# A change to a kernel

A Trainium2 kernel in raw Bass. Each change is traced through the code before it is run; then its result is given, and at the end why.

## The inputs

The reference program's inputs, by name, type and shape:

~~~text
L0_attn_x: float32 [2, 1024, 128]
L0_attn_time_mix_k: float32 [1, 1, 128]
L0_attn_time_mix_v: float32 [1, 1, 128]
L0_attn_time_mix_r: float32 [1, 1, 128]
L0_attn_time_decay: float32 [128]
L0_attn_time_first: float32 [128]
L0_attn_Wk: float32 [128, 128]
L0_attn_Wv: float32 [128, 128]
L0_attn_Wr: float32 [128, 128]
L0_attn_Wo: float32 [128, 128]
L0_ffn_Ws: float32 [128, 8]
L0_ffn_bs: float32 [8]
L0_ffn_Wg: float32 [8, 128, 344]
L0_ffn_Wu: float32 [8, 128, 344]
L0_ffn_Wd: float32 [8, 344, 128]
L1_attn_Wq: float32 [128, 128]
L1_attn_Wk: float32 [128, 128]
L1_attn_Wv: float32 [128, 128]
L1_attn_Wg: float32 [128, 128]
L1_attn_Wo: float32 [128, 128]
L1_attn_gn_w: float32 [128]
L1_attn_gn_b: float32 [128]
L1_ffn_rw1: float32 [128, 128]
L1_ffn_rb1: float32 [128]
L1_ffn_rw2: float32 [128, 8]
L1_ffn_rb2: float32 [8]
L1_ffn_we1: float32 [8, 128, 512]
L1_ffn_be1: float32 [8, 512]
L1_ffn_we2: float32 [8, 512, 128]
L1_ffn_be2: float32 [8, 128]
~~~

## The kernel

This version passes the check below. Parts that the changes do not touch are left out, as marked.

~~~python
from contextlib import ExitStack
import numpy as np
import concourse.bass as bass
from concourse import mybir
F32 = mybir.dt.float32
F32R = mybir.dt.float32r
BF16 = mybir.dt.bfloat16
I32 = mybir.dt.int32
ALU = mybir.AluOpType
ACT = mybir.ActivationFunctionType
AX = mybir.AxisListType
P = 128
NB, S = 2, 1024
T = NB * S
NT = S // P
HALF = 512
NH = S // HALF
HT = HALF // P
E, K = 8, 2
# ... lines 20 to 22 left out
WE = [W0, W1]
# ... lines 24 to 27 left out
GRP = 4
NSB = GRP * -(-(K * S // P + E - 1) // GRP)
NS = NB * NSB
NG = NS // GRP
BODY = 2 * GRP
# ... lines 33 to 40 stand in the diff
NCH = S // P
EPS = 1e-5
BETWEEN = [(4, 1, {"sum": 2, "square": 3, "var": 4, "tr": NCH - 2}),
           (5, 0, {"square": 0, "var": 0, "tr": 1, "z": 2, "logits": 3, "pick": 4, "count": 4, "slots": 5, "tanh": 5})]
RSQRT_MAGIC = float(0x5F3759DF)
MIX, DECAY, FIRST, RB1 = 0, 3, 4, 5
WS = 6
BS = WS + 2 * E
NCOL = BS + 2 * E
K_ID, K_BLOCK, K_GQ, K_GK = (P * i for i in range(4))
K_TIE = 4 * P
K_SEG = K_TIE + E * E
# ... lines 53 to 56 left out
K_QUAD = K_G128 + 1
K_PART = K_QUAD + 4
NCONST = K_PART + 3
B_TRI, B_ONE, B_SEL = 0, P, 2 * P
NBC = B_SEL + E * P
M_MIX, M_O, M_QK, M_VG, M_RO, M_R1 = 0, 3 * P, 4 * P, 8 * P, 10 * P, 11 * P
NSQ = 12 * P
NBIAS = F1 + P
class Steps:
    def __init__(self, sem, names):
        self.sem, self.names = sem, list(names)
    def done(self, rnd, name):
        return rnd * len(self.names) + (self.names.index(name) + 1)
# ... lines 70 to 77 left out
def build_block(nc, x_in, w0_in, w1_in, cols_in, sq_in, gn_in, const_in, bconst_in, bias_in, rope_in, decay_in, out):
    ctx = ExitStack()
    with ctx:
        def sb(name, shape, dt=F32):
            return ctx.enter_context(nc.sbuf_tensor(name, shape, dt))
        def sem(name):
            return ctx.enter_context(nc.semaphore(name))
        xs_dram = [nc.dram_tensor(f"slots_in{b}", [NSB * P, P], F32).ap() for b in range(NB)]
# ... lines 86 to 88 left out
        colv = sb("colv", [P, NCOL])
        sq = sb("sq", [P, NSQ])
        const = sb("const", [P, NCONST])
        bconst = sb("bconst", [P, NBC], BF16)
        bparts = sb("bparts", [P, NBIAS], BF16)
# ... lines 94 to 101 left out
        beats = sb("beats", [P, 2, NT * E * E])
# ... lines 103 to 125 left out
        ys = sb("ys", [P, 2, GRP, P])
# ... lines 127 to 133 left out
            cursor[0] += n
            assert cursor[0] <= AR
            return heads(ap, *shape) if len(shape) > 1 else ap
# ... lines 137 to 143 stand in the diff
        rw_pp, rw_aa, rw_bb = (carve(1 + S) for _ in range(3))
        rw_ex = carve(NH, 4, HALF)
        rw_th = zT[:]
        rw_t = carve(HALF)
        rw_w = carve(6, P)
        rw_v = carve(5)
# ... lines 150 to 155 left out
        r_qm = heads(beats[:, 0, :], 4, P)
# ... lines 157 to 160 left out
        r_osq = beats[:, 1, :]
        r_st = carve(3, HT * H)
        r_mean = carve(HT * H)
        bank = [ctx.enter_context(nc.psum_tensor(f"bank{i}", [P, HALF], F32)) for i in range(8)]
        up = bank[0:4]
        hT = bank[4:6]
        xT = bank[6]
        ybank = bank[7]
        ntr = bank[5:7]
# ... lines 170 to 184 stand in the diff
        added = sem("added")
        mixed = sem("mixed")
        split_hi = sem("split_hi")
# ... lines 188 to 194 stand in the diff
        NM_ACT = Steps(sem("nm_act"), [f"{s}{i}" for s in ("sq", "xnT") for i in range(NH)])
        ROUTE = ["lg", "gt", "eq", "tie", "beat", "rank", "sel", "pick0", "pick1", "picked", "two", "gap",
                 "cnt", "pre", "sum", "tile127", "tiles_i", "tiles", "end", "start", "before", "base", "slot", "mine",
                 "pos", "idx", "ended", "owner", "te", "w0", "w1"]
        RT_PE = [Steps(sem("rt0_pe"), ["logits", "count"]), Steps(sem("rt1_pe"), ["z0", "z1", "logits", "count"])]
        RT_ACT = [Steps(sem("rt0_act"), ["tanh"]), Steps(sem("rt1_act"), ["z0", "z1", "tanh"])]
        RT_DVE = [Steps(sem("rt0_dve"), ROUTE), Steps(sem("rt1_dve"), ["res0", "res1"] + ROUTE)]
        ADDS = ["a0"] + [s for t in range(1, NT) for s in (f"a{t}", f"b{t - 1}")] + [f"b{NT - 1}"]
        ADD_DVE = Steps(sem("add_dve"), ADDS)
        ADD_POOL = Steps(sem("add_pool"), [f"{n}{s}_{i}" for i in range(NH) for n in "mx" for s in range(K)])
# ... lines 205 to 220 left out
        RW_SET = Steps(sem("rw_set"), [f"omm{i}" for i in range(3)] + [f"w{i}" for i in range(6)]
                       + ["neg", "pp0", "aa0", "bb0"])
        RW_EXP = Steps(sem("rw_exp"), ["exp"])
        RW_EXPS = Steps(sem("rw_exps"), [f"exp{i}" for i in range(NH)])
# ... lines 225 to 231 stand in the diff
                          ("kv", "aa", "bb", "n1", "n2", "num")]
                       + [f"{s}{i}" for i in range(NH) for s in ("rec", "wkv", "rwkv")] + [f"x{i}" for i in range(NH)])
        RE_PE = Steps(sem("re_pe"), ["proj0", "tr0", "proj1"]
                      + [s for c in range(NCH) for s in
                         [s for q in range(4) for s in [f"sc{c}_{q}"] + ([f"out{c - 1}_{q}"] if c else [])]
                         + [f"cross{c}", f"kv{c}"]
                         + ([f"tr{c + 1}"] if c + 1 < NCH else []) + ([f"proj{c + 2}"] if c + 2 < NCH else [])]
                      + [f"out{NCH - 1}_{q}" for q in range(4)])
        RO_PE = Steps(sem("ro_pe"), [s for i in range(NH) for s in (f"oT{i}", f"o{i}")])
        KT = [f"kT{{0}}_{q}" for q in range(4)] + ["qgT{0}"]
        RE_ACT = Steps(sem("re_act"), ["v0", "gate0"] + [s.format(0) for s in KT] + ["v1", "gate1"]
# ... lines 243 to 247 left out
        RO_ACT = Steps(sem("ro_act"), ["oc1", "sq1"] + [f"oT{i}" for i in range(NH)])
        GN = [["sum", "cen"], ["var", "eps", "guess"] + NEWTON, ["norm", "gw"], ["gb", "og"]]
        ROPE = ["t1_", "t2_", "qk", "qg", "kg"]
        RE_DVE = Steps(sem("re_dve"), [f"{s}0" for s in ROPE] + ["qm0"]
# ... lines 252 to 256 left out
        RO_DVE = Steps(sem("ro_dve"), [n + "_1" for part in GN for n in part] + [f"x{i}" for i in range(NH)])
# ... lines 258 to 261 left out
        def w_part(k, e, lo):
            own = w[:, 2 * e * WE[k]:2 * (e + 1) * WE[k]]
            down = own[:, 2 * WD[k]:].rearrange("p (c s d) -> p c s d", c=CH[k], s=2)[:, :, lo, :]
            return own[:, lo * WD[k]:(lo + 1) * WD[k]], down
        def w_raw(k, e):
            own = stage[k][:, e, :]
            return own[:, 0:WD[k]], heads(own[:, WD[k]:], CH[k], P)
        def group(slots, q):
            b, g = divmod(q, NG // NB)
            return slots[b].rearrange("(j p) d -> p j d", p=P)[:, g * GRP:(g + 1) * GRP, :]
# ... lines 272 to 280 left out
        def norm_views(f, b, i):
            rows = slice(b * NT + i * HT, b * NT + (i + 1) * HT)
            return (xn[:, norm_slot(f, b), i * HT:(i + 1) * HT, :], x[:, rows, :],
# ... lines 284 to 286 left out
        def expert_loop(eng, first, body, rest):
            first()
# ... lines 289 to 292 left out
            rest()
        @block.sync
        def _(sp):
# ... lines 296 to 313 stand in the diff
                for q in range(NG + 4):
                    if q >= 4:
                        i = q - 4
                        sp.wait_ge(ex.y_copied, GRP // 2 * (vq + i + 1) + 1)
                        sp.dma_start(group(ys_dram, i), ys[:, i % 2, :, :]).then_inc(ex.st_ys[i % 2], 16)
                    if q < NG:
                        sp.wait_ge(scattered, NB * n + q // (NG // NB) + 1)
                        if q >= 2:
                            sp.wait_ge(ex.xT_ready, vq + q - 1)
                        sp.dma_start(xs[:, q % 2, :, :], group(xs_dram, q)).then_inc(ld_xs[q % 2], 16)
            experts(0)
            sp.wait_ge(mixed, NB)
            for e in range(E):
                sp.dma_start(stage[1][:, e, :], w1_in[e, :, :]).then_inc(ld_w[e], 16)
# ... lines 328 to 330 left out
            for b in range(NB):
                sp.wait_ge(added, NB * SUB[5] + b + 1)
                sp.dma_start(out[:, b * NT:(b + 1) * NT, :], x[:, b * NT:(b + 1) * NT, :]).then_inc(st_out, 16)
            sp.wait_ge(st_out, 16 * NB)
        @block.tensor
        def _(pe):
# ... lines 337 to 339 left out
            def after(steps, rnd, name):
                pe.wait_ge(steps.sem, steps.done(rnd, name))
            def norm(f, b):
                for i in range(NH):
                    norm_half(f, b, i, ntr[i])
            def norm_half(f, b, i, to):
                after(NORM, norm_round(f, b), f"xn{i}")
                for t in range(HT):
                    last = nc.tensor.transpose(to[:, t * P:(t + 1) * P], xn[:, norm_slot(f, b), i * HT + t, :], ident)
                last.then_inc(NM_PE.sem, 1)
            def route(f, b):
                route_logits(f, b)
                route_count(f, b, rbank)
            def route_logits(f, b):
                if KIND[f] == 1:
                    after(NM_ACT, norm_round(f, b), f"xnT{NH - 1}")
                    for i in range(NH):
                        route_hidden(f, b, i, zbank[i])
                route_scores(f, b, rbank)
# ... lines 359 to 361 left out
            def route_scores(f, b, to):
# ... lines 363 to 365 left out
                src = (xnT[:, 1:1 + S], zT)[k]
                for t in range(NT):
                    if k == 1 and t % HT == 0:
                        after(RT_ACT[1], CALL[f] * NB + b, f"z{t // HT}")
                    last = mm(to[:, t * E:(t + 1) * E], src[:, t * P:(t + 1) * P],
                              colv[:, WS + k * E:WS + (k + 1) * E], start=True, stop=True)
                last.then_inc(RT_PE[k].sem, 1)
            def route_count(f, b, to):
                k = KIND[f]
                after(RT_DVE[k], CALL[f] * NB + b, "sel")
                mm(to[:, 64:128], bconst[:, B_TRI:B_TRI + P], sel[:], start=True, stop=True)
                mm(to[:, 128:192], bconst[:, B_ONE:B_ONE + P], sel[:], start=True, stop=True).then_inc(RT_PE[k].sem, 1)
            def experts(f):
# ... lines 379 to 385 left out
                def transpose_in(q, i, passes):
                    pe.wait_ge(ld_xs[i], 16 * (SUB[f] * NR + passes))
                    for t in range(GRP):
                        last = nc.tensor.transpose(xT[:, t * P:(t + 1) * P], xs[:, i, t, :], ident)
                    last.then_inc(ex.xT_ready, 1)
                def project_up(j, i, e, q):
# ... lines 392 to 406 left out
                    for po, s in parts:
                        last = mm(po, lo, w_of(k, e, s, n), start=False, stop=True)
                    last.then_inc(ex.up_ready, 1)
                def transpose_h(j, i):
                    pe.wait_ge(ex.h_done, v0 + (j + 1 + 2))
                    pe.wait_ge(ex.lo_ready, v0 + (j + 1))
                    for c in range(ch):
                        last = nc.tensor.transpose(hT[i % 2][:, c * P:(c + 1) * P], h[:, i % 2, c * P:(c + 1) * P], ident)
                    last.then_inc(ex.hT_ready, 1)
                def project_down(j, i, e, pair):
# ... lines 417 to 421 left out
                    for c in range(ch):
# ... lines 423 to 425 left out
                        last = mm(y[:, 0:P], lo, w_of(k, e, s, P), start=False, stop=(c == ch - 1), skip_group_check=True)
                    if k == 1:
                        last = mm(y[:, 0:P], bconst[:, bass.ds(e * P + B_SEL, P)], bparts[:, F1:NBIAS], start=False, stop=True,
                                  skip_group_check=True)
                    last.then_inc(ex.down_done, 1)
                def first():
                    after(RT_DVE[k], CALL[f] * NB + NB - 1, "te")
                    if CALL[f] == 0:
                        pe.wait_ge(split_lo, 2 * (k + 1) * E)
# ... lines 435 to 451 left out
                            transpose_in(q + 1, 0, r + 2)
                def rest():
                    transpose_h(NS - 1, BODY - 1)
# ... lines 455 to 463 stand in the diff
                        elif b and s == "r":
                            after(RW_ACT, b - 1, f"th{i}")
                        elif b:
                            after(RW_DVE, b - 1, f"n2{i}")
                        po = bank[first + i][:]
                        mm(po, rw_w[:, 2 * j, :], xnT[:, 1 + i * HALF:1 + (i + 1) * HALF], start=True, stop=False)
                        mm(po, rw_w[:, 2 * j + 1, :], xnT[:, i * HALF:(i + 1) * HALF], start=False, stop=True)\
                            .then_inc(RW_PE.sem, 1)
            def rwkv_out(b):
                for i in range(NH):
                    after(RW_DVE, b, f"rwkv{i}")
                    for t in range(HT):
                        last = mm(bank[6 + i][:, t * P:(t + 1) * P], rw_ex[:, i, 0, t * P:(t + 1) * P], sq[:, M_O:M_O + P],
                                  start=True, stop=True)
                    last.then_inc(RW_OUT.sem, 1)
            o = bank[7]
            def project(b, c):
# ... lines 481 to 487 left out
                mm(bank[1][:, 0:2 * P], xt, sq[:, M_VG:M_VG + 2 * P], start=True, stop=True).then_inc(RE_PE.sem, 1)
            def transpose(b, c):
                after(RE_DVE, b, f"kg{c}")
                for j, src in enumerate((r_qk[:, c % 2, 0:P], r_qk[:, c % 2, P:2 * P], r_qkg[:, c % 2, 0:P])):
                    last = nc.tensor.transpose(bank[2][:, j * P:(j + 1) * P], src, ident)
                last.then_inc(RE_PE.sem, 1)
            def within(b, c, q):
                after(RE_DVE, b, f"A{c}_{q}")
                for hd in range(4 * q, 4 * q + 4):
                    at = (c % HT) * P + hd * DH
                    last = mm(o[:, at:at + DH], r_A[:, c % 2, hd * P:(hd + 1) * P],
                              r_v[:, c % 3, hd * DH:(hd + 1) * DH],
                              start=False, stop=(hd == H - 1), skip_group_check=True)
                last.then_inc(RE_PE.sem, 1)
# ... lines 502 to 549 left out
            def between_left(b, c):
# ... lines 551 to 558 left out
                if c == at.get("count"):
                    after(RT_DVE[1], v, "pre")
            def retention_end(b):
                for i in range(NH):
                    after(RE_DVE if i == 0 else RO_DVE, b, f"og_{i}")
                    for t in range(HT):
                        last = nc.tensor.transpose(bank[3][:, t * P:(t + 1) * P], r_og[:, i, t * P:(t + 1) * P], ident)
                    last.then_inc(RO_PE.sem, 1)
                    after(RO_ACT, b, f"oT{i}")
                    for t in range(HT):
                        last = mm(bank[5 + i][:, t * P:(t + 1) * P], r_ogT[:, i, t * P:(t + 1) * P], sq[:, M_RO:M_RO + P],
                                  start=True, stop=True)
                    last.then_inc(RO_PE.sem, 1)
                after(RO_DVE, b, f"x{NH - 1}")
# ... lines 573 to 590 stand in the diff
            rwkv_out(1)
            after(RW_DVE, 1, f"x{NH - 1}")
            norm(2, 1)
            route(2, 1)
            experts(2)
            for b in range(NB):
                norm(3, b)
                route(3, b)
            experts(3)
            norm(4, 0)
# ... lines 601 to 606 left out
            norm(5, 1)
            route(5, 1)
            experts(5)
        @block.scalar
        def _(act):
            def after(steps, rnd, name):
                act.wait_ge(steps.sem, steps.done(rnd, name))
            def run(dst, src, func, steps, **kw):
                nc.scalar.activation(dst, src, func, **kw).then_inc(steps.sem, 1)
            def split_weights(k, es):
                for e in es:
                    act.wait_ge(ld_w[e], 16 * (k + 1))
                    for dst, src in zip(w_part(k, e, 0), w_raw(k, e)):
                        nc.scalar.activation(dst, src, ACT.Copy).then_inc(split_hi, 1)
            def norm(f, b):
                norm_squares(f, b)
                norm_copy(f, b)
# ... lines 624 to 634 left out
            def route(f, b):
                route_hidden(f, b)
                route_weights(f, b)
# ... lines 638 to 644 left out
            def route_weights(f, b):
                k = KIND[f]
                v = CALL[f] * NB + b
                after(RT_DVE[k], v, "gap")
                run(gap[:, 1, :], gap[:, 0, :], ACT.Tanh, RT_ACT[k], scale=0.5)
            def experts(f):
# ... lines 651 to 671 left out
                def first():
# ... lines 673 to 736 left out
            def between(b, c):
# ... lines 738 to 745 left out
                if c == at.get("tanh"):
                    route_weights(f_next, b_next)
            def retention_end(b):
                square(b, 1)
                for i in range(NH):
# ... lines 751 to 764 stand in the diff
            rwkv_gate(0)
            norm(1, 1)
            rwkv_gate(1)
# ... lines 768 to 771 left out
            route(2, 0)
            norm(2, 1)
            route(2, 1)
# ... lines 775 to 783 stand in the diff
            experts(3)
            norm_copy(4, 0)
            retention_start(0)
# ... lines 787 to 791 left out
            norm(5, 1)
            route(5, 1)
            experts(5)
        @block.gpsimd
        def _(pool):
# ... lines 797 to 809 stand in the diff
                            .then_inc(scatter, 16)
                pool.wait_ge(scatter, 16 * K * NT * (NB * SUB[f] + b + 1))
                pool.sem_inc(scattered, 1)
            def gather_row(f, b):
                n = NB * SUB[f] + b
                for i in range(2):
                    pool.wait_ge(EX[KIND[f]].st_ys[i], 16 * (CALL[f] * NG // 2 + (b + 1) * NG // NB // 2 + 1))
# ... lines 817 to 821 left out
            def add(f, b):
                n, v = NB * SUB[f] + b, POOL_ADDS.index((f, b))
                after(RT_DVE[KIND[f]], CALL[f] * NB + b, "w1")
                if KIND[f] == 1:
                    after(RT_DVE[1], CALL[f] * NB + b, "res1")
                for i in range(NH):
                    tiles_of = slice(i * HT, (i + 1) * HT)
                    _, row, _, _, _, _ = norm_views(f, b, i)
                    for t in range(i * HT, (i + 1) * HT):
                        pool.wait_ge(gathered[t], 16 * K * (n + 1))
                    for s in range(K):
                        y = yg[:, s, tiles_of, :]
                        nc.gpsimd.tensor_tensor(y, y, per_token(cw[:, b, s, tiles_of]), ALU.mult).then_inc(ADD_POOL.sem, 1)
                    for s in range(K):
                        after(ADD_POOL, v, f"x0_{i}" if s else f"m1_{i}")
                        nc.gpsimd.tensor_tensor(row, row, yg[:, s, tiles_of, :], ALU.add).then_inc(ADD_POOL.sem, 1)
                after(ADD_POOL, v, f"x1_{NH - 1}")
                pool.sem_inc(added, 1)
            def norm(f, b):
                n = norm_round(f, b)
                var, y, t = (stat[:, a, :] for a in range(1, 4))
                def step(ins):
                    ins.then_inc(NORM.sem, 1)
                last = "guess"
                for i in range(3):
                    after(NORM, n, last)
                    step(nc.gpsimd.tensor_tensor(t, y, y, ALU.mult))
                    after(NORM, n, f"newton{i}a")
                    step(nc.gpsimd.tensor_tensor(t, t, var, ALU.mult))
                    after(NORM, n, f"newton{i}b")
                    step(nc.gpsimd.tensor_scalar(t, t, -0.5, 1.5, ALU.mult, ALU.add))
                    after(NORM, n, f"newton{i}c")
                    step(nc.gpsimd.tensor_tensor(y, y, t, ALU.mult))
                    last = f"newton{i}d"
                after(NORM, n, last)
                for i in range(NH):
                    dst, _, _, _, root, _ = norm_views(f, b, i)
                    step(nc.gpsimd.tensor_tensor(dst, dst, per_token(root), ALU.mult))
            def rwkv_denominators(b):
                for i in range(NH):
                    den, e1, e2 = (rw_ex[:, i, a, :] for a in range(1, 4))
                    after(RW_DVE, b, f"bb{i}")
# ... lines 864 to 879 stand in the diff
            add(2, 0)
            gather_row(2, 1)
# ... lines 882 to 887 left out
            norm(4, 1)
            norm(5, 0)
# ... lines 890 to 895 left out
        def _(dve):
            V = nc.vector
            def after(steps, rnd, name):
                dve.wait_ge(steps.sem, steps.done(rnd, name))
            def split_weights(k, es):
                for e in es:
                    for i, (dst, src, hi) in enumerate(zip(w_part(k, e, 1), w_raw(k, e), w_part(k, e, 0))):
                        dve.wait_ge(split_hi, 2 * (k * E + e) + i + 1)
                        V.tensor_tensor(dst, src, hi.bitcast(F32), ALU.subtract).then_inc(split_lo, 1)
# ... lines 905 to 907 left out
            def newton(steps, r, var, y, t, tag=""):
                last = "guess"
                for i in range(3):
# ... lines 911 to 916 left out
                    last = f"newton{i}d"
                after(steps, r, last + tag)
            def norm(f, b):
                norm_centred(f, b)
                norm_vars(f, b)
                norm_scaled(f, b)
# ... lines 923 to 927 left out
            def norm_scaled(f, b):
                norm_root(f, b)
                for i in range(NH):
                    norm_scale(f, b, i)
# ... lines 932 to 934 left out
            def norm_centre(f, b, i):
# ... lines 936 to 941 left out
                dst, src, total, _, _, _ = norm_views(f, b, i)
                V.scalar_tensor_tensor(dst, per_token(total), -1.0 / P, src, ALU.mult, ALU.add).then_inc(NORM.sem, 1)
            def norm_root(f, b):
                newton(NORM, norm_round(f, b), stat[:, 1, :], stat[:, 2, :], stat[:, 3, :])
            def norm_scale(f, b, i):
                after(NORM, norm_round(f, b), f"newton2d")
                dst, _, _, _, y, _ = norm_views(f, b, i)
                V.tensor_tensor(dst, dst, per_token(y), ALU.mult).then_inc(NORM.sem, 1)
            def norm_sum(f, b, i):
# ... lines 951 to 956 left out
                V.tensor_reduce(total, src, AX.X, ALU.add).then_inc(NORM.sem, 1)
# ... lines 958 to 966 left out
            def route(f, b):
                route_pick(f, b, rbank)
                route_slots(f, b, rbank)
                route_part(f, b, rbank, "weights")
            def route_pick(f, b, src):
                if KIND[f] == 1:
                    route_part(f, b, src, "res0")
                    route_part(f, b, src, "res1")
                for part in ("gt", "eq", "tie", "beat", "rank", "sel"):
                    route_part(f, b, src, part)
                route_part(f, b, src, "two")
            def route_slots(f, b, src):
                for part in ("cnt", "tiles", "end", "slot", "idx", "te"):
                    route_part(f, b, src, part)
# ... lines 981 to 989 left out
            def route_part(f, b, src, part):
# ... lines 991 to 996 left out
                def step(ins):
                    ins.then_inc(R.sem, 1)
# ... lines 999 to 1084 left out
            def experts(f):
# ... lines 1086 to 1088 left out
                def split_x(q, i):
                    dve.wait_ge(ex.xhi_ready, vq + (q + 1))
                    V.tensor_tensor(xT_lo[:, i, :], xT[:], xT_hi[:, i, :].bitcast(F32), ALU.subtract).then_inc(ex.xlo_ready, 1)
# ... lines 1092 to 1096 left out
                def split_h(j, i):
                    dve.wait_ge(ex.hi_ready, v0 + (j + 1))
                    V.tensor_tensor(hT_lo[:, i % HR, 0:ch * P], hT[i % 2][:, 0:ch * P], hT_hi[:, i % HR, 0:ch * P].bitcast(F32),
                                    ALU.subtract).then_inc(ex.lo_ready, 1)
# ... lines 1101 to 1107 left out
                def first():
# ... lines 1109 to 1127 left out
                expert_loop(dve, first, body, rest)
            def add_experts(f, b):
                n, v = NB * SUB[f] + b, DVE_ADDS.index((f, b))
                def add(s, t):
                    row = x[:, b * NT + t, :]
                    V.scalar_tensor_tensor(row, yg[:, s, t, :], cw[:, b, s, t:t + 1], row, ALU.mult, ALU.add)\
                        .then_inc(ADD_DVE.sem, 1)
                for t in range(NT):
                    dve.wait_ge(gathered[t], 16 * K * (n + 1))
                    add(0, t)
                    if t:
                        after(ADD_DVE, v, f"a{t - 1}")
                        add(1, t - 1)
                after(ADD_DVE, v, f"a{NT - 1}")
# ... lines 1142 to 1162 stand in the diff
            def rwkv_step(ins):
                ins.then_inc(RW_DVE.sem, 1)
            def rwkv_exponents(b, i):
                step = rwkv_step
# ... lines 1167 to 1172 stand in the diff
                    after(RW_DVE, b, f"e2{i - 1}")
                step(V.tensor_tensor_scan(pp1, w.to_broadcast([P, HALF]), k, start, ALU.add, ALU.max))
                after(RW_DVE, b, f"pp{i}")
                step(V.scalar_tensor_tensor(e1b, pp0, w, pp1, ALU.add, ALU.subtract))
                step(V.tensor_tensor(e2b, k, pp1, ALU.subtract))
                step(V.scalar_tensor_tensor(rw_t, k, u, pp0, ALU.add, ALU.max))
                after(RW_DVE, b, f"p{i}")
                step(V.tensor_tensor(e1, pp0, rw_t, ALU.subtract))
                step(V.scalar_tensor_tensor(e2, k, u, rw_t, ALU.add, ALU.subtract))
            def rwkv_sums(b, i):
                step = rwkv_step
                e1b, e2b, e1, e2 = (rw_ex[:, i, a, :] for a in range(4))
                num = e1b
                v = bank[2 + i][:]
                aa0, aa1, aa_start = rwkv_halves(rw_aa, i)
                _, bb1, bb_start = rwkv_halves(rw_bb, i)
                after(RW_EXPS, b, f"exp{i}")
                after(RW_PE, b, f"v{i}")
                after(RW_DVE, b, f"num{i - 1}" if i else f"e2{NH - 1}")
                step(V.tensor_tensor(rw_t, e2b, v, ALU.mult))
                after(RW_DVE, b, f"kv{i}")
                step(V.tensor_tensor_scan(aa1, e1b, rw_t, aa_start, ALU.mult, ALU.add))
                step(V.tensor_tensor_scan(bb1, e1b, e2b, bb_start, ALU.mult, ALU.add))
                after(RW_DVE, b, f"bb{i}")
                step(V.tensor_tensor(num, e1, aa0, ALU.mult))
                step(V.tensor_tensor(rw_t, e2, v, ALU.mult))
                after(RW_DVE, b, f"n2{i}")
                step(V.tensor_tensor(num, num, rw_t, ALU.add))
# ... lines 1201 to 1213 stand in the diff
                after(RW_DVE, b, f"wkv{i}")
                after(RW_ACT, b, f"th{i}")
                step(V.scalar_tensor_tensor(wkv, rw_th[:, i * HALF:(i + 1) * HALF], 1.0, wkv, ALU.add, ALU.mult))
            def rwkv_add(b):
                step = rwkv_step
                for i in range(NH):
                    after(RW_OUT, b, f"o{i}")
                    rows = slice(b * NT + i * HT, b * NT + (i + 1) * HT)
                    step(V.scalar_tensor_tensor(x[:, rows, :], heads(bank[6 + i][:], HT, P), 0.5, x[:, rows, :],
                                                ALU.mult, ALU.add))
                after(RW_DVE, b, f"x{NH - 1}")
                dve.sem_inc(mixed, 1)
            def re_step(ins):
                ins.then_inc(RE_DVE.sem, 1)
            def rotate(b, c):
                step = re_step
                after(RE_PE, b, f"proj{c}")
                for i, dst in enumerate((r_t1, r_t2)):
                    table = rope[:, i, c, :].unsqueeze(1).to_broadcast([P, 2 * H, DH])
                    step(V.tensor_tensor(heads(dst, 2 * H, DH), heads(bank[0][:, i * 2 * P:(i + 1) * 2 * P], 2 * H, DH),
# ... lines 1234 to 1238 left out
                step(V.tensor_tensor(qkg[:, 0:P], qk[:, 0:P], const[:, K_GQ:K_GQ + P], ALU.mult))
                step(V.tensor_tensor(qkg[:, P:2 * P], qk[:, P:2 * P], const[:, K_GK:K_GK + P], ALU.mult))
# ... lines 1241 to 1244 left out
            def head_norm(b, i, part):
# ... lines 1246 to 1249 left out
                def step(ins):
                    ins.then_inc(D.sem, 1)
# ... lines 1252 to 1291 left out
            def retention(b):
                step = re_step
                for c in range(NCH):
# ... lines 1295 to 1306 left out
                    step(V.scalar_tensor_tensor(r_S, r_S, const[:, K_G128:K_G128 + 1], r_kv, ALU.mult, ALU.add))
# ... lines 1308 to 1315 left out
            def retention_end(b):
                for i in range(NH):
                    after(RO_PE, b, f"o{i}")
                    rows = slice(b * NT + i * HT, b * NT + (i + 1) * HT)
                    V.tensor_tensor(x[:, rows, :], x[:, rows, :], heads(bank[5 + i][:], HT, P), ALU.add)\
# ... lines 1321 to 1387 stand in the diff
            experts(3)
            norm_scaled(4, 0)
            dve.wait_ge(ld_ret, 16 * 3)
# ... lines 1391 to 1398 left out
            route_part(5, 0, ntr[1], "weights")
# ... lines 1400 to 1404 left out
def constants():
# ... lines 1406 to 1409 left out
    const = np.zeros((P, NCONST), f32)
# ... lines 1411 to 1415 left out
    const[:, K_SEG:K_SEG + E * NT] = np.tile(np.arange(NT) > 0, E)
# ... lines 1417 to 1422 left out
    bconst = np.zeros((P, NBC), f32)
# ... lines 1424 to 1465 left out
    const, bconst, decay, rope = constants()
# ... lines 1467 to 1475 left out
~~~

## The check

Each version is built for the chip and then run in the instruction-level simulator with its race detector on. The run must end, and the outputs must be finite and agree with the reference within bounds. A version can fail by a data race, a semaphore race, a deadlock, NaN or inf, wrong values, a read of memory that it has not written, or a refusal by the build. The simulator fills memory that was never written with NaN and refuses most reads of bytes that still belong to an earlier tile.

## Change 1, to the kernel above

~~~diff
--- before.py
+++ after.py
@@ -33,8 +33,8 @@
 NR = NS // BODY
 NEXT = {0: 1, 2: 3, 3: 4}
 AHEAD = {"sum": 3, "centre": 4, "square": 5, "var": 6}
-POOL_ADDS = [(0, 0), (0, 1), (2, 0), (3, 0), (3, 1), (5, 0)]
-DVE_ADDS = [(2, 1), (5, 1)]
+POOL_ADDS = [(0, 0), (2, 0), (3, 0), (3, 1), (5, 0)]
+DVE_ADDS = [(0, 1), (2, 1), (5, 1)]
 HR = 4
 LAG = 3
 H, DH = 16, 8
@@ -137,7 +137,7 @@
         stage = [carve(E, W0)]
         start = yg[:, :, :, :].rearrange("p a b c -> p (a b c)")
         bconst_raw, bias_raw = start[:, 0:NBC], start[:, NBC:NBC + NBIAS]
-        bias_part = beats[:, 0, 0:NBIAS // 2].bitcast(BF16)
+        bias_part = start[:, 0:NBIAS // 2].bitcast(BF16)
         cursor[0] = 0
         stage.append(carve(E, W1))
         cursor[0] = 0
@@ -170,15 +170,18 @@
         rbank = bank[4]
         zbank = bank[0:2]
         score = bank[3:7]
-        ld_x = sem("ld_x")
-        ld_small = sem("ld_small")
+        ld_x = [sem(f"ld_x{b}") for b in range(NB)]
+        ld_const = sem("ld_const")
+        ld_bconst = sem("ld_bconst")
+        ld_bias = sem("ld_bias")
+        ld_sq = sem("ld_sq")
         ld_ret = sem("ld_ret")
         ld_w = [sem(f"ld_w{e}") for e in range(E)]
         ld_xs = [sem(f"ld_xs{i}") for i in range(2)]
         st_out = sem("st_out")
         zero_made = sem("zero_made")
         zero_kept = sem("zero_kept")
-        st_zero = sem("st_zero")
+        st_zero = [sem(f"st_zero{b}") for b in range(NB)]
         scatter = sem("scatter")
         scattered = sem("scattered")
         gathered = [sem(f"gathered{t}") for t in range(NT)]
@@ -188,7 +191,7 @@
         split_lo = sem("split_lo")
         ret_zero = sem("ret_zero")
         NEWTON = [f"newton{i}{s}" for i in range(3) for s in "abcd"]
-        SET_DVE = Steps(sem("set_dve"), ["bconst", "p1", "r1", "b1", "p2", "r2", "b2", "p3", "b3"])
+        SETUP = Steps(sem("setup"), ["bconst", "p1", "r1", "b1", "p2", "r2", "m2", "b2", "p3", "m3", "b3"])
         NORM = Steps(sem("nm_dve"), [f"{s}{i}" for s in ("sum", "cen", "var") for i in range(NH)]
                    + ["eps", "guess"] + NEWTON + [f"xn{i}" for i in range(NH)])
         NM_PE = Steps(sem("nm_pe"), [f"tr{i}" for i in range(NH)])
@@ -225,7 +228,6 @@
         RW_PE = Steps(sem("rw_pe"), [f"{s}{i}" for s in "krv" for i in range(NH)])
         RW_OUT = Steps(sem("rw_out"), [f"o{i}" for i in range(NH)])
         RW_POOL = Steps(sem("rw_pool"), [f"{s}{i}" for i in range(NH) for s in ("d1", "den")])
-        RW_DEN = Steps(sem("rw_den"), RW_POOL.names)
         RW_ACT = Steps(sem("rw_act"), [f"th{i}" for i in range(NH)])
         RW_DVE = Steps(sem("rw_dve"), [f"{s}{i}" for i in range(NH) for s in ("pp", "e1b", "e2b", "p", "e1", "e2")]
                        + [f"{s}{i}" for i in range(NH) for s in
@@ -296,18 +298,27 @@
             for k in range(2):
                 for i in range(2):
                     sp.sem_inc(EX[k].st_ys[i], 16)
-            sp.dma_start(x[:, :, :], x_in).then_inc(ld_x, 16)
-            for dst, src in ((const, const_in), (colv, cols_in), (bconst_raw, bconst_in), (bias_raw, bias_in),
-                             (sq, sq_in)):
-                sp.dma_start(dst[:, :], src).then_inc(ld_small, 16)
+            def load_x(b):
+                rows = slice(b * NT, (b + 1) * NT)
+                sp.dma_start(x[:, rows, :], x_in[:, rows, :]).then_inc(ld_x[b], 16)
+            def zero(b):
+                for q in range(b * NG // NB, (b + 1) * NG // NB):
+                    sp.dma_start(group(xs_dram, q), ys[:, q % 2, :, :]).then_inc(st_zero[b], 16)
+            load_x(0)
+            sp.dma_start(const[:, :], const_in).then_inc(ld_const, 16)
+            sp.dma_start(colv[:, :], cols_in).then_inc(ld_const, 16)
+            sp.dma_start(bconst_raw, bconst_in).then_inc(ld_bconst, 16)
+            load_x(1)
+            sp.dma_start(bias_raw, bias_in).then_inc(ld_bias, 16)
+            sp.wait_ge(zero_made, 1)
+            zero(0)
             for e in range(E):
                 sp.dma_start(stage[0][:, e, :], w0_in[e, :, :]).then_inc(ld_w[e], 16)
+            zero(1)
+            sp.dma_start(sq[:, :], sq_in).then_inc(ld_sq, 16)
             sp.dma_start(gn[:], gn_in).then_inc(ld_ret, 16)
             sp.dma_start(decay[:], decay_in).then_inc(ld_ret, 16)
             sp.dma_start(rope[:, :, :, :], rope_in).then_inc(ld_ret, 16)
-            sp.wait_ge(zero_made, 1)
-            for q in range(NG):
-                sp.dma_start(group(xs_dram, q), ys[:, q % 2, :, :]).then_inc(st_zero, 16)
             def experts(f):
                 k = KIND[f]
                 ex, vq, n = EX[k], CALL[f] * NG, SUB[f]
@@ -455,9 +466,9 @@
                     for i in range(LAG):
                         project_down(NS - LAG + i, BODY - LAG + i, owner_of(BODY - LAG + i), (NS - LAG + i) // 2)
                 expert_loop(pe, first, body, rest)
-            def rwkv_in(b):
+            def rwkv_in(b, which):
                 after(NM_ACT, norm_round(1, b), f"xnT{NH - 1}")
-                for s, j, first in (("k", 0, 0), ("r", 2, 4), ("v", 1, 2)):
+                for s, j, first in which:
                     for i in range(NH):
                         if b and s == "k":
                             after(RW_DVE, b - 1, f"e2{i}")
@@ -573,18 +584,24 @@
             for k in range(2):
                 pe.sem_inc(EX[k].hT_ready, 2)
                 pe.sem_inc(EX[k].down_done, HR)
-            pe.wait_ge(ld_small, 16 * 5)
-            for b in range(NB):
-                norm(0, b)
-                route(0, b)
+            pe.wait_ge(ld_const, 16 * 2)
+            norm(0, 0)
+            route_logits(0, 0)
+            norm(0, 1)
+            after(SETUP, 0, "bconst")
+            route_count(0, 0, rbank)
+            after(RT_DVE[0], 0, "pre")
+            route(0, 1)
             experts(0)
             norm(1, 0)
             after(RW_SET, 0, "bb0")
-            rwkv_in(0)
+            keys, others = [("k", 0, 0)], [("r", 2, 4), ("v", 1, 2)]
+            rwkv_in(0, keys + others)
             after(RW_ACT, 0, f"th{NH - 1}")
             norm(1, 1)
-            rwkv_in(1)
+            rwkv_in(1, keys)
             rwkv_out(0)
+            rwkv_in(1, others)
             after(RW_ACT, 1, f"th{NH - 1}")
             norm(2, 0)
             route(2, 0)
@@ -751,14 +768,15 @@
                     after(RO_PE, b, f"oT{i}")
                     run(r_ogT[:, i, :], bank[3][:], ACT.Copy, RO_ACT)
             act.sem_inc(EX[1].h_done, 2)
-            act.wait_ge(ld_small, 16 * 5)
+            act.wait_ge(ld_const, 16 * 2)
             for b in range(NB):
                 norm(0, b)
-                route(0, b)
+            for b in range(NB):
                 split_weights(0, range(b * E // NB, (b + 1) * E // NB))
+                route_weights(0, b)
+            act.wait_ge(split_lo, 2 * E)
+            nc.scalar.activation(rw_v[:, 3:4], colv[:, DECAY:DECAY + 1], ACT.Exp).then_inc(RW_EXP.sem, 1)
             experts(0)
-            after(RW_SET, 0, "omm2")
-            nc.scalar.activation(rw_v[:, 3:4], colv[:, DECAY:DECAY + 1], ACT.Exp).then_inc(RW_EXP.sem, 1)
             norm_copy(1, 0)
             rwkv_exp(0, 0)
             rwkv_exp(0, 1)
@@ -775,9 +793,9 @@
             experts(2)
             act.wait_ge(EX[0].down_done, 2 * NS + HR)
             norm_copy(3, 0)
-            split_weights(1, range(E // 2))
+            split_weights(1, range(E // 4))
             route_hidden(3, 0)
-            split_weights(1, range(E // 2, E))
+            split_weights(1, range(E // 4, E))
             route_weights(3, 0)
             norm(3, 1)
             route(3, 1)
@@ -797,13 +815,55 @@
             nc.gpsimd.memset(ys[:, :, :, :], 0.0).then_inc(zero_made, 1)
             nc.gpsimd.memset(xnT[:, 0:1], 0.0).then_inc(zero_kept, 1)
             nc.gpsimd.memset(h[:, :, :], 0.0).then_inc(zero_kept, 1)
-            pool.wait_ge(st_zero, 16 * NG)
             def after(steps, rnd, name):
                 pool.wait_ge(steps.sem, steps.done(rnd, name))
+            def bias_setup():
+                def step(ins):
+                    ins.then_inc(SETUP.sem, 1)
+                pool.wait_ge(ld_bconst, 16)
+                step(nc.gpsimd.tensor_copy(bconst[:], bconst_raw))
+                pool.wait_ge(ld_const, 16 * 2)
+                pool.wait_ge(ld_bias, 16)
+                last = "bconst"
+                for i in range(3):
+                    after(SETUP, 0, last)
+                    step(nc.gpsimd.tensor_copy(bias_part, bias_raw))
+                    after(SETUP, 0, f"p{i + 1}")
+                    if i < 2:
+                        step(nc.gpsimd.tensor_tensor(bias_raw, bias_raw, bias_part, ALU.subtract))
+                        after(SETUP, 0, f"r{i + 1}")
+                    own = const[:, K_PART + i:K_PART + i + 1]
+                    if i == 0:
+                        step(nc.gpsimd.tensor_scalar(bparts[:], bias_part, own, None, ALU.mult))
+                    else:
+                        step(nc.gpsimd.tensor_scalar(bias_part, bias_part, own, None, ALU.mult))
+                        after(SETUP, 0, f"m{i + 1}")
+                        step(nc.gpsimd.tensor_tensor(bparts[:], bparts[:], bias_part, ALU.add))
+                    last = f"b{i + 1}"
+                after(SETUP, 0, last)
+            def rwkv_setup():
+                def step(ins):
+                    ins.then_inc(RW_SET.sem, 1)
+                pool.wait_ge(split_lo, 2 * E)
+                pool.wait_ge(ld_sq, 16)
+                for j in range(3):
+                    step(nc.gpsimd.tensor_scalar(rw_v[:, j:j + 1], colv[:, MIX + j:MIX + j + 1], -1.0, 1.0, ALU.mult, ALU.add))
+                after(RW_SET, 0, "omm2")
+                for j in range(3):
+                    w = sq[:, M_MIX + j * P:M_MIX + (j + 1) * P]
+                    step(nc.gpsimd.tensor_scalar(rw_w[:, 2 * j, :], w, colv[:, MIX + j:MIX + j + 1], None, ALU.mult))
+                    step(nc.gpsimd.tensor_scalar(rw_w[:, 2 * j + 1, :], w, rw_v[:, j:j + 1], None, ALU.mult))
+                after(RW_EXP, 0, "exp")
+                step(nc.gpsimd.tensor_scalar(rw_v[:, 4:5], rw_v[:, 3:4], -1.0, None, ALU.mult))
+                for buf, value in ((rw_pp, -1e30), (rw_aa, 0.0), (rw_bb, 0.0)):
+                    step(nc.gpsimd.memset(buf[:, 0:1], value))
+                after(RW_SET, 0, "bb0")
             def offset(b, s, t):
                 return bass.IndirectOffsetOnAxis(idx[:, b, s * NT + t:s * NT + t + 1], 0)
             def scatter_row(f, b):
                 after(RT_DVE[KIND[f]], CALL[f] * NB + b, "idx")
+                if f == 0:
+                    pool.wait_ge(st_zero[b], 16 * NG // NB)
                 for s in range(K):
                     for t in range(NT):
                         pool.indirect_dma_start(xs_dram[b], offset(b, s, t), xn[:, norm_slot(f, b), t, :], None)\
@@ -864,16 +924,16 @@
                     nc.gpsimd.tensor_tensor(den, e1, rw_bb[:, i * HALF:(i + 1) * HALF], ALU.mult).then_inc(RW_POOL.sem, 1)
                     after(RW_POOL, b, f"d1{i}")
                     nc.gpsimd.tensor_tensor(den, den, e2, ALU.add).then_inc(RW_POOL.sem, 1)
+            bias_setup()
             scatter_row(0, 0)
             scatter_row(0, 1)
+            rwkv_setup()
             gather_row(0, 0)
             add(0, 0)
-            norm(1, 0)
             gather_row(0, 1)
-            add(0, 1)
             rwkv_denominators(0)
-            norm(1, 1)
             norm(2, 0)
+            rwkv_denominators(1)
             scatter_row(2, 0)
             scatter_row(2, 1)
             gather_row(2, 0)
@@ -1142,21 +1202,6 @@
                 add(1, NT - 1)
                 after(ADD_DVE, v, f"b{NT - 1}")
                 dve.sem_inc(added, 1)
-            def rwkv_setup():
-                def step(ins):
-                    ins.then_inc(RW_SET.sem, 1)
-                for j in range(3):
-                    step(V.tensor_scalar(rw_v[:, j:j + 1], colv[:, MIX + j:MIX + j + 1], -1.0, 1.0, ALU.mult, ALU.add))
-                after(RW_SET, 0, "omm2")
-                for j in range(3):
-                    w = sq[:, M_MIX + j * P:M_MIX + (j + 1) * P]
-                    step(V.tensor_scalar(rw_w[:, 2 * j, :], w, colv[:, MIX + j:MIX + j + 1], None, ALU.mult))
-                    step(V.tensor_scalar(rw_w[:, 2 * j + 1, :], w, rw_v[:, j:j + 1], None, ALU.mult))
-                after(RW_EXP, 0, "exp")
-                step(V.tensor_scalar(rw_v[:, 4:5], rw_v[:, 3:4], -1.0, None, ALU.mult))
-                for buf, value in ((rw_pp, -1e30), (rw_aa, 0.0), (rw_bb, 0.0)):
-                    step(V.memset(buf[:, 0:1], value))
-                after(RW_SET, 0, "bb0")
             def rwkv_halves(buf, i):
                 s = i * HALF
                 return buf[:, s:s + HALF], buf[:, s + 1:s + 1 + HALF], buf[:, s:s + 1]
@@ -1167,6 +1212,7 @@
                 w, u = rw_v[:, 4:5], colv[:, FIRST:FIRST + 1]
                 e1b, e2b, e1, e2 = (rw_ex[:, i, a, :] for a in range(4))
                 k = bank[i][:]
+                after(RW_SET, 0, "bb0")
                 pp0, pp1, start = rwkv_halves(rw_pp, i)
                 after(RW_PE, b, f"k{i}")
                 if i:
@@ -1201,13 +1247,7 @@
             def rwkv_out(b, i):
                 step = rwkv_step
                 wkv, den, e1, e2 = (rw_ex[:, i, a, :] for a in range(4))
-                if b:
-                    V.tensor_tensor(den, e1, rwkv_halves(rw_bb, i)[0], ALU.mult).then_inc(RW_DEN.sem, 1)
-                    after(RW_DEN, 0, f"d1{i}")
-                    V.tensor_tensor(den, den, e2, ALU.add).then_inc(RW_DEN.sem, 1)
-                    after(RW_DEN, 0, f"den{i}")
-                else:
-                    after(RW_POOL, 0, f"den{i}")
+                after(RW_POOL, b, f"den{i}")
                 step(V.reciprocal(den, den))
                 after(RW_DVE, b, f"rec{i}")
                 step(V.tensor_tensor(wkv, wkv, den, ALU.mult))
@@ -1321,67 +1361,54 @@
                         .then_inc(RO_DVE.sem, 1)
                 after(RO_DVE, b, f"x{NH - 1}")
                 dve.sem_inc(mixed, 1)
-            def bias_setup():
-                def step(ins):
-                    ins.then_inc(SET_DVE.sem, 1)
-                step(V.tensor_copy(bconst[:], bconst_raw))
-                last = None
-                for i in range(3):
-                    if last:
-                        after(SET_DVE, 0, last)
-                    step(V.tensor_copy(bias_part, bias_raw))
-                    after(SET_DVE, 0, f"p{i + 1}")
-                    if i < 2:
-                        step(V.tensor_tensor(bias_raw, bias_raw, bias_part, ALU.subtract))
-                        last = f"b{i + 1}"
-                    own = const[:, K_PART + i:K_PART + i + 1]
-                    if i == 0:
-                        step(V.tensor_scalar(bparts[:], bias_part, own, None, ALU.mult))
-                    else:
-                        step(V.scalar_tensor_tensor(bparts[:], bias_part, own, bparts[:], ALU.mult, ALU.add))
-                after(SET_DVE, 0, "b3")
             dve.sem_inc(EX[0].h_done, 2)
             for k in range(2):
                 dve.sem_inc(EX[k].lo_ready, 2)
                 dve.sem_inc(EX[k].y_copied, 1)
-            dve.wait_ge(ld_x, 16)
-            dve.wait_ge(ld_small, 16 * 5)
-            bias_setup()
+            dve.wait_ge(ld_const, 16 * 2)
             dve.wait_ge(zero_kept, 2)
             for b in range(NB):
+                dve.wait_ge(ld_x[b], 16)
                 norm(0, b)
-                route(0, b)
+            for b in range(NB):
+                route_pick(0, b, rbank)
+                route_slots(0, b, rbank)
                 split_weights(0, range(b * E // NB, (b + 1) * E // NB))
+                route_part(0, b, rbank, "weights")
             experts(0)
-            rwkv_setup()
+            norm_scaled(1, 0)
             for i in range(NH):
                 rwkv_exponents(0, i)
             for i in range(NH):
                 rwkv_sums(0, i)
+            add_experts(0, 1)
             norm_centred(1, 1)
             rwkv_out(0, 0)
             norm_vars(1, 1)
+            norm_scaled(1, 1)
             rwkv_out(0, 1)
+            rwkv_exponents(1, 0)
+            rwkv_exponents(1, 1)
             rwkv_add(0)
             norm_centred(2, 0)
-            rwkv_exponents(1, 0)
+            rwkv_sums(1, 0)
             norm_vars(2, 0)
-            rwkv_exponents(1, 1)
+            rwkv_sums(1, 1)
             route_pick(2, 0, rbank)
-            rwkv_sums(1, 0)
+            rwkv_out(1, 0)
             route_slots(2, 0, rbank)
-            rwkv_sums(1, 1)
+            rwkv_out(1, 1)
             route_part(2, 0, rbank, "weights")
-            rwkv_out(1, 0)
-            rwkv_out(1, 1)
             rwkv_add(1)
             norm(2, 1)
             route(2, 1)
             experts(2)
             norm_scaled(3, 0)
-            split_weights(1, range(E // 2))
-            route(3, 0)
-            split_weights(1, range(E // 2, E))
+            split_weights(1, range(E // 4))
+            route_pick(3, 0, rbank)
+            route_slots(3, 0, rbank)
+            split_weights(1, range(E // 4, E))
+            route_part(3, 0, rbank, "weights")
             add_experts(2, 1)
             norm(3, 1)
             route(3, 1)
~~~

### Trace

1. Hunks in order.
- `POOL_ADDS`/`DVE_ADDS`: add (0,1) goes from Pool to DVE (`yg`, `x`, `cw`, `added`).
- `bias_part` moves from `beats` into `start`, a view of `yg`.
- Semaphores: `ld_x`, `st_zero` per batch; `ld_small` split into `ld_const`, `ld_bconst`, `ld_bias`, `ld_sq`.
- `SET_DVE` becomes `SETUP` with m2, m3; `RW_DEN` goes.
- SP: loads reordered, zeroing split by batch.
- PE: layer 0 logits/count split; `rwkv_in` takes `which`; batch 1 keys precede `rwkv_out(0)`, r and v follow it.
- ACT: norms of layer 0 first, exp before `experts(0)`, `E // 4` split.
- Pool: `bias_setup`, `rwkv_setup`, both denominators; norms of layer 1 leave.
- DVE: `norm_scaled(1, *)`, `add_experts(0, 1)`, `rwkv_exponents(1, *)` before `rwkv_add(0)`, batch 1 steps shifted.

2. Add rounds. Pool runs (0,0),(2,0),(3,0),(3,1),(5,0) and DVE (0,1),(2,1),(5,1), the list orders, so `v` is 0,1,2,... on each. `added` reaches 1 from Pool. DVE waits `gathered[t] >= 16*2*2 = 64` for (0,1), and Pool issues those gathers after `sem_inc(added, 1)` of (0,0). The increments are ordered, and the counts fit.

3. Does `bias_part` overwrite `bias_raw`? NBC = 256 + 8*128 = 1280. `yg` per partition looks like K*NT*P = 2048 columns (its declaration is not shown), so NBIAS is at most 768 and half of it 384. Those columns lie in `bconst_raw`, whose only printed reader finishes under `after(SETUP, 0, last)` with last = "bconst". Steps run bconst, p1, r1, b1, p2, r2, m2, b2, p3, m3, b3, matching the names. The GpSimd operands are all SBUF. The final wait on b3 precedes the gathers into `yg`.

4. Constants on PE. `bconst` is covered by `after(SETUP, 0, "bconst")` before `route_count(0, 0, rbank)`. `bparts` has no direct wait, but Pool ends `bias_setup` before `scatter_row(0, 0)`, and PE reaches the first projection through `scattered` and `ld_xs`. `sq` comes through `pool.wait_ge(ld_sq, 16)` and then RW_SET "bb0", waited for by PE before `rwkv_in(0, ...)`. All three chains hold.

5. Layer 0 routing. PE writes `rbank` for (0,1) after `after(RT_DVE[0], 0, "pre")`; the pick names and "pre" come before that value. The reads inside `route_part` are left out. ACT splits weights of experts 0 to 3, then does tanh 0; DVE does pick, slots, split, weights in a compatible order. SP loads `ld_w` after `zero_made` alone. No cycle appears: ACT's wait `split_lo >= 16` is met by DVE before `experts(0)`, and what that DVE work needs of ACT is already issued by ACT.

6. `rwkv_setup` on Pool. `rw_v`, `rw_w` and the buffer heads are carved over `stage[0]`. `pool.wait_ge(split_lo, 2 * E)` means all 16 low parts were written, each after its high part. "exp" is produced by ACT after the same wait. Its DVE readers wait for "bb0" in `rwkv_exponents`. This closes.

7. Zeroing. NSB = 24, NS = 48, NG = 12, so each `st_zero[b]` gets 6*16 = 96, and `16 * NG // NB` = 96. Could `ys` be overwritten while `zero(1)` still reads it? The first xs load needs only `scattered >= 1`, which depends on `st_zero[0]`. Only `scatter_row(0, 1)` waits for `st_zero[1]`, and no printed wait of a `ys` writer does. The Trainium skill's DMA page says that a later descriptor's completion on the same queue and engine implies earlier ones finished reading, which may cover this through `ld_xs`. The `ys` writers are left out; the place remains a possible race.

8. Norm rounds. DVE now runs all of round (1,0), then sum to xn of (1,1), then begins (2,0); Pool takes the newton and xn parts of (2,0) after "guess". `NORM` therefore still counts in one order. Pool's `rwkv_denominators(1)` follows `norm(2, 0)`, whose inputs DVE supplies before `rwkv_out(1, 0)`. No deadlock here.

9. PSUM in the new PE order. Keys of batch 1 go to banks 0 and 1 after `e2{i}` of batch 0. `rwkv_out(0)` uses banks 6 and 7. r goes to banks 4 and 5 after `th{i}`, v to 2 and 3 after `n2{i}`. Bank 6, used by norm(1,1), has been copied, since `rwkv_in` waits for NM_ACT. The banks are sound.

10. SBUF under the same reorder: who still reads `rw_ex[:, i, 0, :]`? For batch 0, DVE's `rwkv_out` leaves wkv there: `wkv, den, e1, e2 = (rw_ex[:, i, a, :] ...)`. PE reads it as the stationary operand: `mm(bank[6 + i]..., rw_ex[:, i, 0, t * P:(t + 1) * P], sq[:, M_O:M_O + P], ...)`, then increments RW_OUT. In `rwkv_exponents(1, i)`, DVE writes the same bytes: `e1b` is `rw_ex[:, i, 0, :]`, in `V.scalar_tensor_tensor(e1b, pp0, w, pp1, ...)`.

11. Which wait separates them? Formerly `rwkv_add(0)` came first, with `after(RW_OUT, b, f"o{i}")` for i = 0, 1, so PE's 8 matmuls were complete. Now DVE runs `rwkv_out(0, 1)`, `rwkv_exponents(1, 0)`, `rwkv_exponents(1, 1)`, and only then `rwkv_add(0)`. The waits of `rwkv_exponents(1, 0)` before its `e1b` write are RW_SET "bb0", RW_PE k0 of round 1, and RW_DVE pp0.

12. Does k0 or k1 of round 1 cover it? PE's order is `rwkv_in(1, keys)`, then `rwkv_out(0)`: the k increments precede the reads of `rw_ex`, so they prove nothing about them. For i = 1, DVE waits for k1, also earlier. DVE's waits in `rwkv_out(0, *)` are on den (Pool), th (ACT) and itself.

13. By hand: PE finishes k1 of batch 1, waits for `rwkv0`, issues 4 matmuls from `rw_ex[:, 0, 0, :]`, waits for `rwkv1`, issues 4 from `rw_ex[:, 1, 0, :]`. DVE, after `rwkv1` and k0, runs the pp scan and writes `e1b` of half 0, later of half 1. The engines are independent, and no semaphore runs from these reads to these writes. ACT's exp on `rw_ex` comes after the exponents and waits for no printed RW_OUT either.

14. Other moved pieces: `rwkv_sums(1, 0)` comes after `rwkv_add(0)` and is ordered. `rw_pp` heads are set once. `E // 4` splits cover 0 to 1 and 2 to 7, so counts stay complete.

15. Weighing: step 10 is a write over an operand that another engine may still be reading, unordered on every schedule since the RW_OUT wait now comes after the write. Step 7 is a weaker candidate of the same class. No deadlock or build refusal was found. The forecast is that the race detector reports PE reads of `rw_ex[:, i, 0, :]` against DVE's `e1b` write.

Verdict before the run: it fails with a data race (chance of passing: 6 in 100).

### Result

The version deadlocked.

~~~text
DeadlockException: Deadlock detected!
simulate(): machine quiescent with 69 timeline(s) still parked — deadlock:
  core 0 I-10680: parked on SemWait { wait: SyncWait { sync_type: semaphore, id: 138, ant_name: Some("nm_dve"), wait_mode: sem_ge_imm, wait_value: Some(96), wait_reg: None }, receive_overhead_ns: 35 }
  core 0 I-12100: parked on SemWait { wait: SyncWait { sync_type: semaphore, id: 184, ant_name: Some("rw_dve"), wait_mode: sem_ge_imm, wait_value: Some(33), wait_reg: None }, receive_overhead_ns: 7 }
[cut]
~~~

## Trying a fix

`RW_DVE` has 32 names: 12 exponent steps, 12 sums, 6 output steps, then x0 and x1. The wait on `rw_dve` for 33 is batch 1's pp0, in DVE's `rwkv_exponents(1, 0)`. The change places it before `rwkv_add(0)`, so only 30 increments precede its scan. The scan makes 31; the missing x0 and x1 stand behind the parked wait. `NORM` has 22 names, so `nm_dve` 96 = 4 * 22 + 8 is "guess" of layer 2, batch 0, awaited by Pool's `norm(2, 0)`; DVE supplies it later. The message is cut after these two waits. The repair must restore list order and finish PE's reads of `rw_ex[:, i, 0, :]` before `e1b` overwrites them (steps 10 to 13). A separate semaphore for x0 and x1 would leave that race; moving `rwkv_add(0)` ahead settles both.

~~~diff
--- before.py
+++ after.py
@@ -1388,7 +1388,7 @@
             norm_scaled(1, 1)
             rwkv_out(0, 1)
+            rwkv_add(0)
             rwkv_exponents(1, 0)
             rwkv_exponents(1, 1)
-            rwkv_add(0)
             norm_centred(2, 0)
             rwkv_sums(1, 0)
~~~

With the add first, x0 and x1 bring `rw_dve` to 32 and pp0 brings it to 33. The add waits for RW_OUT, whose matmuls need only `rwkv0` and `rwkv1` of batch 0, already issued, so no cycle arises; the same wait orders `e1b` after PE's reads. The early keys and both Pool denominators stay. Risks are the unprinted ACT order around `rwkv_exp(1, i)`, hidden later faults, and the `ys` reads of step 7, likely ordered by ring order. Passing is more likely than not. Chance of passing: 80 in 100.

The patched version passed the check.

The run confirms that the message's deadlock is gone and that no race was reported; no chip ran it. The patch cures both faults but over-orders: half 0's exponents now wait for `o1` and both adds, so they no longer overlap PE's `rwkv_out(0)`. The bytes of half 0 need only `o0` before `e1b`; it is the order of the `RW_DVE` list that asks for both adds. The forecast's "need only `rwkv0` and `rwkv1`" is false: PE first issues `rwkv_in(1, keys)`, with waits on NM_ACT and `e2{i}`. Naming round 4 as layer 2, batch 0 guessed at left-out `norm_round`.

## Why change 1 failed

The deciding rule is the code's own: `Steps.done` returns `rnd * len(self.names)` plus a position, so a value in a later round presumes every increment of the earlier rounds. Before the change `rwkv_add(0)` ran first and kept that true; its `RW_OUT` waits also protected `rw_ex`. A chip would hang too: the wait needs increments queued behind it on one engine.

The trace in hindsight. Step 8 checked `NORM` for one counting order and wrote "No deadlock here", but never recounted `RW_DVE`, whose steps the same hunk reordered. Step 11 listed the wait "RW_DVE pp0" without its value, as if an own-engine wait were met once the scan ends. The names list and `rnd * len(self.names)` were both printed.

Steps 10 to 13 did find a missing order between PE's reads of `rw_ex[:, i, 0, :]` and the `e1b` write. But `e1b` stands after the stuck wait, so the run in step 13 never gets there. Step 15's forecast of a race report and the verdict's "data race" fall with it. The patched version closes that place as well, since the `RW_OUT` waits of `rwkv_add(0)` again precede the exponents. Whether the race would be reported with the counts alone corrected was not run.

The lesser suspicion of step 7 (`st_zero[1]`) sits in lines that the patched version keeps, and the simulator reported nothing there. Within one ring a later packet's write comes after an earlier packet's read, so the zeroing's reads are safe from a write that is ordered after the `ld_xs` load on the same rings. Whether that covers each `ys` writer rests on left-out lines.

To carry over. When steps that count on one semaphore change their order, within a round or across rounds, recount every wait whose value is computed as round times list length plus a position, waits on the engine's own steps included. Do this before looking for races behind those waits.
